# A change to a kernel

A Trainium2 kernel in Tile for eight cores. Each change is traced through the code before it is run; then its result is given, and at the end why.

## The inputs

From the reference program:

~~~python
kernel_name = 'mk_recurrent_d1_jaxref_r8_307a46'
~~~

The reference program's inputs, by name, type and shape, before any split over the cores:

~~~text
L0_attn_x: bfloat16 [2, 2048, 128]
L0_attn_cpe1_w: bfloat16 [128, 1, 3]
L0_attn_cpe1_b: bfloat16 [128]
L0_attn_norm1_g: bfloat16 [128]
L0_attn_norm1_b: bfloat16 [128]
L0_attn_in_w: bfloat16 [128, 128]
L0_attn_in_b: bfloat16 [128]
L0_attn_actp_w: bfloat16 [128, 128]
L0_attn_actp_b: bfloat16 [128]
L0_attn_dwc_w: bfloat16 [128, 1, 3]
L0_attn_dwc_b: bfloat16 [128]
L0_attn_qk_w: bfloat16 [128, 256]
L0_attn_qk_b: bfloat16 [256]
L0_attn_lepe_w: bfloat16 [128, 1, 3]
L0_attn_lepe_b: bfloat16 [128]
L0_attn_out_w: bfloat16 [128, 128]
L0_attn_out_b: bfloat16 [128]
L0_attn_cpe2_w: bfloat16 [128, 1, 3]
L0_attn_cpe2_b: bfloat16 [128]
L0_attn_norm2_g: bfloat16 [128]
L0_attn_norm2_b: bfloat16 [128]
L0_attn_fc1_w: bfloat16 [128, 512]
L0_attn_fc1_b: bfloat16 [512]
L0_attn_fc2_w: bfloat16 [512, 128]
L0_attn_fc2_b: bfloat16 [128]
L0_ffn_Wg: bfloat16 [8, 128]
L0_ffn_W1: bfloat16 [8, 256, 128]
L0_ffn_W2: bfloat16 [8, 256, 128]
L0_ffn_W3: bfloat16 [8, 128, 256]
~~~

## The kernel

This version passes the check below.

~~~python
import contextlib
import numpy as np
import ml_dtypes
import concourse.bass as bass
import concourse.tile as tile
from concourse import mybir
from concourse.libnrt import PhysicalAddress, get_dma_mask_from_physical, logical_to_physical_core_id
BF = mybir.dt.bfloat16
F32 = mybir.dt.float32
ACTF = mybir.ActivationFunctionType
OP = mybir.AluOpType
NB = ml_dtypes.bfloat16
C_ID, C_CEN, C_J = 0, 128, 256
KC = 258
C_HM, C_HM2, C_F9, C_E9, C_P0 = 0, 128, 272, 400, 528
KD = 784
def input_shard_spec():
    return {}
def _const_tables():
    t = np.zeros((128, KC), np.float32)
    u = np.zeros((128, KD), np.float32)
    p = np.arange(128)
    t[:, C_ID:C_ID + 128] = np.eye(128)
    t[:, C_CEN:C_CEN + 128] = np.eye(128) - 1.0 / 128
    t[:, C_J] = 1.0 / 128
    same = (p[:, None] // 8) == (p[None, :] // 8)
    u[:, C_HM:C_HM + 128] = same
    u[:, C_HM2:C_HM2 + 128] = same / 2048.0
    u[:, C_HM2 + 128:C_HM2 + 144] = (p[:, None] // 8 == np.arange(16)[None, :]) / 2048.0
    u[p, C_F9 + p % 8] = 1.0
    u[:, C_E9 + 8] = 1.0
    u[0, C_P0:C_P0 + 128] = 1.0
    u[1, C_P0 + 128:C_P0 + 256] = 1.0
    return t.astype(NB), u.astype(NB)
def _ptabs():
    t = np.zeros((8, 72, 144), np.float32)
    w = np.zeros((8, 3, 520), np.float32)
    for me in range(8):
        for r in range(8):
            if r // 4 != me // 4:
                continue
            for i in range(8):
                t[me, r * 9 + i, i:128:8] = 1.0
            t[me, r * 9 + 8, 128:144] = 1.0
        w[me, 0, :] = 1.0
        w[me, 1, 4] = 1.0 if me % 4 == 0 else 0.0
        w[me, 2, 515] = 1.0 if me % 4 == 3 else 0.0
    return t.astype(NB), w.astype(NB)
def _edge():
    t = np.zeros((8, 128, 5), np.float32)
    for me in range(8):
        l, r = me % 4 == 0, me % 4 == 3
        t[me, :, 0] = 0.0 if l else 1.0
        t[me, :, 1] = 0.0 if r else 1.0
        t[me, :, 2:5] = 1e-5
        if l:
            t[me, 0:4, 2] = 1e35
            t[me, 0:3, 3] = 1e35
        if r:
            t[me, 4:8, 2] = 1e35
            t[me, 125:128, 4] = 1e35
    return t
def kernel(tc, ins, outs):
    nc = tc.nc
    A = lambda k: ins["L0_attn_" + k]
    x_in = A("x")[:, :, :].rearrange("b n c -> (b n) c")
    od = outs[0][:, :, :].rearrange("b n c -> (b n) c")
    c1, c2 = _const_tables()
    t72, tind = _ptabs()
    ctab = nc.inline_tensor(c1, name="ctab")
    dtab = nc.inline_tensor(c2, name="dtab")
    ptab = nc.inline_tensor(t72, name="ptab")
    itab = nc.inline_tensor(tind, name="itab")
    btab = nc.inline_tensor(_edge(), name="btab")
    wscr = nc.dram_tensor("wscr", [8, 512], BF)
    with contextlib.ExitStack() as ctx:
        sb = ctx.enter_context(tc.sbuf_pool(name="sb", bufs=1))
        wk = ctx.enter_context(tc.sbuf_pool(name="wk", bufs=10))
        psb = ctx.enter_context(tc.psum_pool(name="psb", bufs=2))
        pex = ctx.enter_context(tc.psum_pool(name="pex", bufs=2))
        pey = ctx.enter_context(tc.psum_pool(name="pey", bufs=2))
        pacc = ctx.enter_context(tc.psum_pool(name="pacc", bufs=1))
        T = lambda name, shape, dt=BF: sb.tile(shape, dt, name=name)
        V, S, P, G, Y = nc.vector, nc.scalar, nc.tensor, nc.gpsimd, nc.sync
        def ring(pool, tag):
            def alloc(dt=F32):
                n = 512 if dt == F32 else 1024
                return pool.tile([128, n], dt, name="ps_" + tag, tag=tag)
            return alloc
        PB, P1, P2 = ring(psb, "b"), ring(pex, "e"), ring(pey, "f")
        turn = [0]
        def PX(dt=F32):
            turn[0] += 1
            return (P1, P2)[turn[0] % 2](dt)
        wall = T("wall", [128, 8, 768])
        all72 = T("all72", [72, 128])
        every = T("every", [128, 7, 2, 256])
        ctx.enter_context(tc.manual_schedule())
        cc = ctx.enter_context(tc.collective(replica_groups=[list(range(8))], shared_outs=[wall[:], all72[:], every[:]], sems=4))
        xa = T("xa", [128, 2, 2, 128])
        xh = T("xh", [128, 128])
        edge = T("edge", [128, 5], F32)
        pt72 = T("pt72", [72, 144])
        ind = T("ind", [128, 520])
        con = T("con", [128, KC])
        con2 = T("con2", [128, KD])
        wdB = T("wdB", [128, 128, 3])
        inw = T("inw", [128, 128])
        actw = T("actw", [128, 128])
        qkw = T("qkw", [128, 256])
        wg = T("wg", [128, 128])
        w1o = T("w1o", [128, 2, 128])
        w2o = T("w2o", [128, 2, 128])
        w3o = T("w3o", [128, 256])
        outw = T("outw", [128, 128])
        f1w = T("f1w", [128, 512])
        f2w = T("f2w", [128, 4, 128])
        fc1c = T("fc1c", [128, 4])
        f1bc = T("f1bc", [128, 4], F32)
        qk2 = T("qk2", [128, 256])
        fin2 = T("fin2", [128, 2, 128])
        finb = T("finb", [128, 2, 128], F32)
        ones = T("ones", [128, 264])
        hl = T("hl", [128, 128])
        wtok = T("wtok", [128, 4, 128])
        names = [("cpe1_w", 3), ("cpe1_b", 1), ("dwc_w", 3), ("dwc_b", 1), ("norm1_g", 1), ("norm1_b", 1), ("in_b", 1),
                 ("lepe_w", 3), ("cpe2_w", 3), ("actp_b", 1), ("lepe_b", 1), ("out_b", 1), ("cpe2_b", 1), ("norm2_g", 1), ("norm2_b", 1)]
        at, o = {}, 0
        for n, w in names:
            at[n] = (o, w)
            o += w
        prm = T("prm", [128, o])
        prf = T("prf", [128, o], F32)
        col16 = lambda n: prm[:, at[n][0]:at[n][0] + 1]
        col = lambda n: prf[:, at[n][0]:at[n][0] + 1]
        tap = lambda n, k: prf[:, at[n][0] + k:at[n][0] + k + 1]
        def lp(eng, n):
            o, w = at[n]
            src = A(n)[:, :, :].rearrange("c o k -> c (o k)") if w == 3 else A(n)[:].rearrange("(c o) -> c o", o=1)
            eng.dma_start(out=prm[:, o:o + w], in_=src)
        zz = T("zz", [128, 128])
        epsb = T("epsb", [128, 1], F32)
        warm = T("warm", [128, 1], F32)
        V.memset(zz[:], 0.0)
        V.memset(wg[:], 0.0)
        V.memset(epsb[:], 1e-5)
        V.memset(xh[:], 0.0)
        pid = Y.partition_id()
        Y.dma_start(out=xa[:], in_=x_in[bass.ds(pid * 512, 512), :].rearrange("(c p j) d -> p c j d", c=2, j=2))
        S.dma_start(out=con[:], in_=ctab[:, :])
        lp(S, "cpe1_w")
        S.dma_start(out=wg[0:8, :], in_=ins["L0_ffn_Wg"][:, :])
        S.activation(out=warm[:], in_=epsb[:], func=ACTF.Sqrt)
        Y.dma_start(out=xh[0:4, :], in_=x_in[bass.ds((pid * 512 + 4092) % 4096, 4), :])
        Y.dma_start(out=xh[4:8, :], in_=x_in[bass.ds((pid * 512 + 512) % 4096, 4), :])
        for n in ("cpe1_b", "norm1_g", "dwc_w", "dwc_b", "norm1_b", "in_b", "out_b", "lepe_w", "cpe2_w", "cpe2_b", "norm2_g"):
            lp(G, n)
        V.memset(ind[:], 0.0)
        V.memset(qk2[:], 0.0)
        V.memset(qk2[0:2, :], 1.0)
        Y.dma_start(out=w1o[:], in_=ins["L0_ffn_W1"][bass.ds(pid, 1), :, :].rearrange("o (p j) d -> p (o j) d", j=2))
        Y.dma_start(out=edge[:], in_=btab[bass.ds(pid, 1), :, :].rearrange("o p k -> (o p) k"))
        Y.dma_start(out=w2o[:], in_=ins["L0_ffn_W2"][bass.ds(pid, 1), :, :].rearrange("o (p j) d -> p (o j) d", j=2))
        Y.dma_start(out=w3o[:], in_=ins["L0_ffn_W3"][bass.ds(pid, 1), :, :].rearrange("o d h -> (o d) h"))
        Y.dma_start(out=wdB[:].rearrange("p c k -> p (c k)"), in_=A("dwc_w")[:, :, :].rearrange("c o k -> (o) (c k)").broadcast_to([128, 384]))
        Y.dma_start(out=inw[:], in_=A("in_w")[:, :])
        Y.dma_start(out=ind[0:3, :], in_=itab[bass.ds(pid, 1), :, :].rearrange("o p k -> (o p) k"))
        Y.dma_start(out=qkw[:], in_=A("qk_w")[:, :])
        Y.dma_start(out=qk2[0:1, :], in_=A("qk_b")[None, :])
        Y.dma_start(out=con2[:], in_=dtab[:, :])
        Y.dma_start(out=actw[:], in_=A("actp_w")[:, :])
        Y.dma_start(out=pt72[:], in_=ptab[bass.ds(pid, 1), :, :].rearrange("o p k -> (o p) k"))
        lp(Y, "actp_b")
        lp(Y, "lepe_b")
        ident = con[:, C_ID:C_ID + 128]
        cen = con[:, C_CEN:C_CEN + 128]
        half = T("half", [128, 8], F32)
        m1 = T("m1", [128, 1], F32)
        mv = T("mv", [128, 5, 2], F32)
        V.memset(half[:], -0.5)
        V.memset(m1[:], -1.0)
        V.memset(mv[:, 4, :], 1.0)
        V.memset(ones[:], 1.0)
        V.memset(hl[:], 0.0)
        V.memset(wtok[:], 0.0)
        pfs = [pacc.tile([128, 512], F32, name=f"pf{c}") for c in range(2)]
        pfc = [p[:, 0:256] for p in pfs]
        def keep(k):
            for _ in range(k):
                P.matmul(pfc[0][:, 0:128], lhsT=zz[:], rhs=zz[:], start=True, stop=True, skip_group_check=True)
        def diag(D, base, n):
            for k in range(3):
                G.tensor_scalar(out=D[k][:], in0=base, scalar1=tap(n, k), scalar2=1.0, op0=OP.mult, op1=OP.mult)
        D1c, D1, DL, D2c, D2 = ([T(f"{n}{k}", [128, 128]) for k in range(3)] for n in ("D1c", "D1", "DL", "D2c", "D2"))
        keep(30)
        oB = at["lepe_w"][0]
        cx = at["cpe2_w"][0] + 1
        V.tensor_copy(out=prf[:, 0:3:2], in_=prm[:, 0:3:2])
        V.tensor_scalar(out=prf[:, 1:2], in0=prm[:, 1:2], scalar1=1.0, scalar2=None, op0=OP.add)
        for k in range(3):
            V.tensor_scalar(out=D1c[k][:], in0=cen, scalar1=tap("cpe1_w", k), scalar2=None, op0=OP.mult)
            S.activation(out=D1[k][:], in_=ident, func=ACTF.Identity, scale=tap("cpe1_w", k))
        st = T("st", [128, 5, 6], F32)
        for cj in range(4):
            V.bn_stats(out=st[:, cj, :], in_=xa[:, cj // 2, cj % 2, :])
        pxr = PX(BF)
        for cj in range(4):
            P.transpose(pxr[:, cj * 128:(cj + 1) * 128], xa[:, cj // 2, cj % 2, :], ident)
        xr = T("xr", [128, 520])
        S.copy(out=xr[:, 0:256], in_=pxr[:, 0:256])
        pgt = PB(BF)
        P.transpose(pgt[:, 0:128], wg[:], ident)
        P.transpose(pgt[:, 128:256], xh[:], ident)
        S.copy(out=xr[:, 256:512], in_=pxr[:, 256:512])
        wgT = T("wgT", [128, 8])
        S.copy(out=wgT[:], in_=pgt[:, 0:8])
        S.copy(out=xr[:, 512:520], in_=pgt[:, 128:136])
        keep(3)
        pca, pcb = PB(), PB()
        P.matmul(pca[:, 0:256], lhsT=cen, rhs=xr[:, 0:256], start=True, stop=True)
        P.matmul(pcb[:, 0:264], lhsT=cen, rhs=xr[:, 256:520], start=True, stop=True)
        pb = PX()
        P.matmul(pb[:, 8:16], lhsT=cen, rhs=wgT[:], start=True, stop=True)
        P.matmul(pb[:, 0:1], lhsT=cen, rhs=col16("cpe1_b"), start=True, stop=True)
        for cj in range(4):
            V.bn_aggr(out=mv[:, cj, :], in_=st[:, cj, :])
        V.bn_stats(out=st[0:8, 4, :], in_=xh[0:8, :])
        sd = T("sd", [128, 5], F32)
        S.activation(out=sd[:, 0:4], in_=mv[:, 0:4, 1], func=ACTF.Sqrt, bias=epsb[:])
        V.bn_aggr(out=mv[0:8, 4, :], in_=st[0:8, 4, :])
        rsb = T("rsb", [128, 5])
        rs0 = T("rs0", [128, 4], F32)
        xc = T("xc", [128, 520])
        S.copy(out=xc[:, 0:256], in_=pca[:, 0:256])
        with nc.allow_low_precision("scale"):
            V.reciprocal(out=rsb[:, 0:4], in_=sd[:, 0:4])
        S.activation(out=sd[:, 4:5], in_=mv[:, 4:5, 1], func=ACTF.Sqrt, bias=edge[:, 2:3])
        S.copy(out=xc[:, 256:520], in_=pcb[:, 0:264])
        bb = T("bb", [128, 16], F32)
        wgc = T("wgc", [128, 16])
        V.tensor_copy(out=wgc[:, 0:8], in_=pb[:, 8:16])
        V.tensor_copy(out=bb[:, 0:1], in_=pb[:, 0:1])
        V.reciprocal(out=rs0[:], in_=sd[:, 0:4])
        V.tensor_tensor(out=wgc[:, 8:16], in0=pb[:, 8:16], in1=wgc[:, 0:8], op=OP.subtract)
        hf = T("hf", [128, 5], F32)
        V.tensor_scalar(out=hf[:], in0=prm[:, 4:9], scalar1=0.5, scalar2=None, op0=OP.mult)
        keep(4)
        psa, psc = PB(), pfs[1]
        for j in range(2):
            P.matmul(psa[:, 128 * j:128 * j + 128], lhsT=rsb[:, j:j + 1].broadcast_to([128, 128]), rhs=ident, start=True, stop=True)
        for j in range(2):
            P.matmul(psc[:, 128 * j:128 * j + 128], lhsT=rsb[:, 2 + j:3 + j].broadcast_to([128, 128]), rhs=ident, start=True, stop=True)
        with nc.allow_low_precision("scale"):
            V.reciprocal(out=rsb[:, 4:5], in_=sd[:, 4:5])
        P.matmul(psc[:, 256:264], lhsT=rsb[:, 4:5].broadcast_to([128, 128]), rhs=ident[:, 0:8], start=True, stop=True)
        pg = PX()
        for cj in range(4):
            P.matmul(pg[:, cj * 16:cj * 16 + 16], lhsT=xr[:, cj * 128:cj * 128 + 128], rhs=wgc[:], start=True, stop=True)
        xn = T("xn", [128, 520])
        xnv = [xn[:, 4 + 256 * c:260 + 256 * c].rearrange("q (p j) -> q j p", j=2) for c in range(2)]
        v3 = lambda a: a.rearrange("q (j p) -> q j p", j=2)
        V.tensor_tensor(out=xnv[0], in0=v3(xc[:, 0:256]), in1=v3(psa[:, 0:256]), op=OP.mult)
        c1x, c1r = v3(xc[:, 256:512]), v3(psc[:, 0:256])
        V.tensor_tensor(out=xnv[1][:, :, 0:4], in0=c1x[:, :, 0:4], in1=c1r[:, :, 0:4], op=OP.mult)
        for o, c in ((0, 0), (4, 516)):
            V.tensor_tensor(out=xn[:, c:c + 4], in0=xc[:, 512 + o:516 + o], in1=psc[:, 256 + o:260 + o], op=OP.mult)
        V.tensor_tensor(out=xnv[1][:, :, 4:128], in0=c1x[:, :, 4:128], in1=c1r[:, :, 4:128], op=OP.mult)
        lg2 = T("lg2", [128, 4, 16], F32)
        wsum = T("wsum", [128, 1], F32)
        V.tensor_copy(out=lg2[:].rearrange("p a b -> p (a b)"), in_=pg[:, 0:64])
        V.reduce_sum(out=wsum[:], in_=hf[:, 0:3], axis=mybir.AxisListType.X)
        inwk = [T(f"inwk{k}", [128, 128]) for k in range(3)]
        wmine = T("wmine", [128, 768])
        pw12 = PX(BF)
        for j in range(2):
            P.transpose(pw12[:, j * 128:(j + 1) * 128], w1o[:, j, :], ident)
        for j in range(2):
            P.transpose(pw12[:, 256 + j * 128:384 + j * 128], w2o[:, j, :], ident)
        S.copy(out=wmine[:, 0:512], in_=pw12[:, 0:512])
        ch1 = [(1, 262), (263, 256)]
        ycs = T("ycs", [128, 520])
        sq = T("sq", [128, 520])
        py1 = []
        def conv1(ci):
            c0, n = ch1[ci]
            py = PB()
            py1.append(py)
            for k in range(3):
                P.matmul(py[:, 0:n], lhsT=D1c[k][:], rhs=xn[:, c0 - 1 + k:c0 - 1 + k + n], start=(k == 0), stop=(k == 2))
            S.activation(out=sq[:, c0:c0 + n], in_=py[:, 0:n], func=ACTF.Square, bias=bb[:, 0:1])
        conv1(0)
        pbi = PX()
        P.matmul(pbi[:, 0:1], lhsT=inw[:], rhs=col16("norm1_b"), start=True, stop=True)
        V.tensor_tensor(out=bb[:, 1:2], in0=pbi[:, 0:1], in1=col16("in_b"), op=OP.add)
        pw3 = PX(BF)
        w3v = w3o[:].rearrange("d (p j) -> d j p", j=2)
        for j in range(2):
            P.transpose(pw3[:, j * 128:(j + 1) * 128], w3v[:, j, :], ident)
        V.tensor_copy(out=wmine[:, 512:768], in_=pw3[:, 0:256])
        V.tensor_tensor(out=inwk[0][:], in0=inw[:], in1=wdB[:, :, 0], op=OP.mult)
        cc.remote_dma_broadcast_einops(wall[:], wmine[:], remote_sem=cc.sems[0], repeat="R p f -> S p R f")
        cc.wait_inc(cc.sems[0], 16, acquire=[wall[:]])
        conv1(1)
        lg = T("lg", [128, 4, 8], F32)
        srt = T("srt", [128, 4, 8], F32)
        s12 = T("s12", [128, 4], F32)
        dl = T("dl", [128, 4, 8], F32)
        msk = T("msk", [128, 4, 8], F32)
        th = T("th", [128, 4, 8], F32)
        G.tensor_scalar(out=hl[:, 0:1], in0=bb[:, 1:2], scalar1=wsum[:], scalar2=hf[:, 3:4], op0=OP.mult, op1=OP.add)
        G.tensor_scalar(out=hl[:, 1:3], in0=hf[:, 0:3:2], scalar1=bb[:, 1:2], scalar2=-1.0, op0=OP.mult, op1=OP.mult)
        for k in range(1, 3):
            G.tensor_tensor(out=inwk[k][:], in0=inw[:], in1=wdB[:, :, k], op=OP.mult)
        G.tensor_tensor(out=lg[:], in0=lg2[:, :, 0:8], in1=lg2[:, :, 8:16], op=OP.add)
        G.tensor_tensor(out=lg[:], in0=lg[:], in1=rs0[:].unsqueeze(2).broadcast_to([128, 4, 8]), op=OP.mult)
        G.tensor_copy(out=prf[:, oB:oB + 6], in_=prm[:, oB:oB + 6])
        G.tensor_copy(out=prf[:, 3:11], in_=prm[:, 3:11])
        diag(DL, ident, "lepe_w")
        G.tensor_scalar(out=prf[:, cx:cx + 1], in0=prf[:, cx:cx + 1], scalar1=1.0, scalar2=1.0, op0=OP.add, op1=OP.mult)
        xn1 = T("xn1", [128, 520])
        xi = T("xi", [128, 520])
        act = T("act", [128, 520])
        def var_cols(sqt, pc):
            pv = PX()
            for i, (c, a, b) in enumerate(pc):
                P.matmul(pv[:, i:i + 1], lhsT=sqt[:, c:c + 128], rhs=con[:, C_J:C_J + 1], start=True, stop=True)
            return pv
        def spread(rr, pc, alloc):
            pB = alloc()
            o = 0
            for i, (c, a, b) in enumerate(pc):
                P.matmul(pB[:, o:o + b - a], lhsT=rr[:, i:i + 1].broadcast_to([128, 128]), rhs=ident[:, a:b], start=True, stop=True)
                o += b - a
            return pB, o
        pcs = [[(1, 0, 128), (126, 3, 128), (135, 119, 128)], [(263, 0, 125), (388, 0, 3), (391, 0, 128)]]
        sds = [T(f"sd1{ci}", [128, 3], F32) for ci in range(2)]
        rrs = [T(f"rr1{ci}", [128, 3]) for ci in range(2)]
        def ln1_sd(ci):
            pv = var_cols(sq, pcs[ci])
            S.activation(out=sds[ci][:], in_=pv[:, 0:3], func=ACTF.Sqrt, bias=edge[:, 3 + ci:4 + ci])
        def ln1_y(ci):
            c0, n = ch1[ci]
            V.tensor_scalar(out=ycs[:, c0:c0 + n], in0=py1[ci][:, 0:n], scalar1=bb[:, 0:1], scalar2=hf[:, 4:5], op0=OP.add, op1=OP.mult)
        def ln1_rr(ci):
            with nc.allow_low_precision("scale"):
                V.reciprocal(out=rrs[ci][:], in_=sds[ci][:])
        pBs = []
        def ln1_mul(ci):
            c0, n = ch1[ci]
            V.tensor_tensor(out=xn1[:, c0:c0 + n], in0=ycs[:, c0:c0 + n], in1=pBs[ci][:, 0:n], op=OP.mult)
        ch3 = [(3, 258), (261, 256)]
        lep = T("lep", [128, 520])
        sho = T("sho", [128, 520])
        def conv(D, src, ci, p):
            c0, n = ch3[ci]
            for k in range(3):
                P.matmul(p[:, 0:n], lhsT=D[k][:], rhs=src[:, c0 - 1 + k:c0 - 1 + k + n], start=(k == 0), stop=(k == 2))
        def conv_out(p, dst, ci, bias):
            c0, n = ch3[ci]
            S.activation(out=dst[:, c0:c0 + n], in_=p[:, 0:n], func=ACTF.Identity, bias=bias)
        conv(D1, xn, 0, pfs[1])
        ln1_sd(0)
        ln1_y(0)
        keep(2)
        ln1_sd(1)
        ln1_rr(0)
        S.activation(out=warm[:], in_=epsb[:], func=ACTF.Tanh)
        keep(2)
        pBs.append(spread(rrs[0], pcs[0], PX)[0])
        pr6 = PX(BF)
        P.transpose(pr6[:, 0:128], hl[:], ident)
        psh = PB()
        conv(D1, xn, 1, psh)
        ln1_y(1)
        ln1_rr(1)
        xib = T("xib", [128, 128])
        V.tensor_copy(out=xib[:], in_=pr6[:, 0:128])
        ln1_mul(0)
        pBs.append(spread(rrs[1], pcs[1], PX)[0])
        xiv = xi[:, 4:516].rearrange("q (c p j) -> q c j p", c=2, j=2)
        kt = T("kt", [128, 4, 128])
        vt = T("vt", [128, 4, 128])
        chx = [(2, 260), (262, 256)]
        pxs = []
        thx = []
        def xi_mm(ci):
            c0, n = chx[ci]
            px = PX()
            P.matmul(px[:, 0:n], lhsT=xib[:], rhs=ind[:, c0:c0 + n], start=True, stop=False)
            for k in range(3):
                P.matmul(px[:, 0:n], lhsT=inwk[k][:], rhs=xn1[:, c0 - 1 + k:c0 - 1 + k + n], start=False, stop=(k == 2))
            pxs.append(px)
            t = wk.tile([128, 264], BF, name="thx")
            thx.append(t)
            S.activation(out=t[:, 0:n], in_=px[:, 0:n], func=ACTF.Tanh)
        def xi_mul(ci):
            c0, n = chx[ci]
            V.scalar_tensor_tensor(out=xi[:, c0:c0 + n], in0=thx[ci][:, 0:n], scalar=1.0, in1=pxs[ci][:, 0:n], op0=OP.add, op1=OP.mult)
            c = 2 if ci == 0 else 516
            G.tensor_scalar(out=xi[:, c:c + 2], in0=xi[:, c:c + 2], scalar1=edge[:, ci:ci + 1], scalar2=1.0, op0=OP.mult, op1=OP.mult)
        V.tensor_tensor(out=bb[:, 11:12], in0=col16("cpe1_b"), in1=col16("out_b"), op=OP.add)
        conv_out(psh, sho, 1, bb[:, 11:12])
        xi_mm(0)
        ln1_mul(1)
        for cj in range(4):
            V.max(out=srt[:, cj, :], in_=lg[:, cj, :])
        xi_mul(0)
        xi_mm(1)
        V.tensor_tensor(out=s12[:], in0=srt[:, :, 0], in1=srt[:, :, 1], op=OP.add)
        V.tensor_tensor(out=msk[:], in0=lg[:], in1=srt[:, :, 1:2].broadcast_to([128, 4, 8]), op=OP.is_ge)
        xi_mul(1)
        V.scalar_tensor_tensor(out=dl[:], in0=s12[:].unsqueeze(2).broadcast_to([128, 4, 8]), scalar=-0.5, in1=lg[:], op0=OP.mult, op1=OP.add)
        conv_out(pfs[1], sho, 0, bb[:, 11:12])
        diag(D2c, cen, "cpe2_w")
        diag(D2, ident, "cpe2_w")
        G.tensor_copy(out=prf[:, oB + 6:oB + 11], in_=prm[:, oB + 6:oB + 11])
        for c in (3, 516):
            G.tensor_scalar(out=sho[:, c:c + 1], in0=sho[:, c:c + 1], scalar1=edge[:, c // 516:c // 516 + 1], scalar2=1.0, op0=OP.mult, op1=OP.mult)
        pks = []
        ek = T("ek", [128, 512])
        ktf = kt[:].rearrange("p a b -> p (a b)")
        vtf = vt[:].rearrange("p a b -> p (a b)")
        def k_mm(c):
            pk = PX()
            for j in range(2):
                o = j * 128
                P.matmul(pk[:, o:o + 128], lhsT=xiv[:, c, j, :], rhs=qkw[:, 128:256], start=True, stop=False)
                P.matmul(pk[:, o:o + 128], lhsT=ones[:, 0:128], rhs=qk2[:, 128:256], start=False, stop=True)
            pks.append(pk)
            S.activation(out=ek[:, 256 * c:256 * c + 256], in_=pk[:, 0:256], func=ACTF.Exp, bias=m1[:])
        def k_out(c):
            V.scalar_tensor_tensor(out=ktf[:, 256 * c:256 * c + 256], in0=ek[:, 256 * c:256 * c + 256], scalar=1.0, in1=pks[c][:, 0:256], op0=OP.min, op1=OP.max)
        pvt = PB(BF)
        pw = PX(BF)
        wT = T("wT", [128, 512])
        wB = T("wB", [128, 8, 512])
        def v_tr(c):
            for j in range(2):
                P.transpose(pvt[:, (2 * c + j) * 128:(2 * c + j + 1) * 128], xiv[:, c, j, :], ident)
        k_mm(0)
        S.activation(out=th[:], in_=dl[:], func=ACTF.Tanh)
        k_mm(1)
        k_out(0)
        V.scalar_tensor_tensor(out=wtok[:, :, 0:8], in0=th[:], scalar=1.0, in1=msk[:], op0=OP.add, op1=OP.mult)
        for c in range(2):
            v_tr(c)
        k_out(1)
        V.tensor_copy(out=vtf[:], in_=pvt[:, 0:512])
        xo = xn[:, 4:516]
        xws = [T(f"xw{e}", [128, 512]) for e in range(8)]
        def xw_p(e):
            p = P2()
            P.matmul(p[:], lhsT=con2[:, C_P0 + 128 * e:C_P0 + 128 * e + 128], rhs=wT[:], start=True, stop=True)
            V.tensor_tensor(out=xws[e][:], in0=xo, in1=p[:], op=OP.mult)
        q = T("q", [128, 520])
        def q_mm(ci, pq):
            c0, n = ch3[ci]
            P.matmul(pq[:, 0:n], lhsT=qkw[:, 0:128], rhs=xi[:, c0:c0 + n], start=True, stop=False)
            P.matmul(pq[:, 0:n], lhsT=qk2[:, 0:128], rhs=ones[:, 0:n], start=False, stop=True)
            eq = wk.tile([128, 264], BF, name="eq")
            S.activation(out=eq[:, 0:n], in_=pq[:, 0:n], func=ACTF.Exp, bias=m1[:])
            return lambda: V.scalar_tensor_tensor(out=q[:, c0:c0 + n], in0=eq[:, 0:n], scalar=1.0, in1=pq[:, 0:n], op0=OP.min, op1=OP.max)
        ggs = {}
        s1s = {}
        def p1(i):
            e, j = i // 2, i % 2
            p = P1()
            P.matmul(p[:], lhsT=wall[:, e, j * 128:(j + 1) * 128], rhs=xo, start=True, stop=True)
            s1s[i] = wk.tile([128, 512], BF, name="s1")
            S.activation(out=s1s[i][:], in_=p[:], func=ACTF.Silu)
        q0 = q_mm(0, PB())
        q1 = q_mm(1, pfs[1])
        for cj in range(4):
            P.transpose(pw[:, cj * 128:(cj + 1) * 128], wtok[:, cj, :], ident)
        S.mul(out=wT[:].rearrange("e (c p j) -> e c j p", c=2, j=2), in_=pw[:, 0:512].rearrange("e (c j p) -> e c j p", c=2, j=2), mul=0.25)
        for e in range(1, 8):
            Y.dma_start(out=wB[:, e, :], in_=wT[e:e + 1, :].unsqueeze(1).broadcast_to([1, 128, 512]))
        lp(Y, "norm2_b")
        Y.dma_start(out=outw[:], in_=A("out_w")[:, :])
        Y.dma_start(out=f1w[:], in_=A("fc1_w")[:, :])
        Y.dma_start(out=fc1c[:], in_=A("fc1_b")[:].rearrange("(k p) -> p k", p=128))
        Y.dma_start(out=f2w[:], in_=A("fc2_w")[:, :].rearrange("(k p) d -> p k d", p=128))
        Y.dma_start(out=fin2[:, 0, :], in_=A("cpe2_b")[None, :].broadcast_to([128, 128]))
        Y.dma_start(out=fin2[:, 1, :], in_=A("fc2_b")[None, :].broadcast_to([128, 128]))
        q0()
        q1()
        pkv = P1()
        pc9 = pfs[0][:, 256:384]
        for cj in range(4):
            P.matmul(pkv[:, 0:128], lhsT=vt[:, cj, :], rhs=kt[:, cj, :], start=(cj == 0), stop=(cj == 3))
        for cj in range(4):
            P.matmul(pc9, lhsT=con2[:, C_E9:C_E9 + 128], rhs=kt[:, cj, :], start=(cj == 0), stop=False, skip_group_check=True)
        kvm = T("kvm", [128, 128])
        V.tensor_tensor(out=kvm[:], in0=pkv[:, 0:128], in1=con2[:, C_HM:C_HM + 128], op=OP.mult)
        p1(0)
        P.matmul(pc9, lhsT=con2[:, C_F9:C_F9 + 128], rhs=kvm[:], start=False, stop=True, skip_group_check=True)
        xw_p(0)
        mine9 = T("mine9", [9, 128])
        V.tensor_copy(out=mine9[:], in_=pfs[0][0:9, 256:384])
        cc.remote_dma_broadcast_einops(all72[:], mine9[:], remote_sem=cc.sems[1], repeat="R p f -> S (R p) f")
        cc.wait_inc(cc.sems[1], 16, acquire=[all72[:]])
        p1(1)
        pls = [PB(), PB()]
        conv(DL, xi, 0, pls[0])
        conv_out(pls[0], lep, 0, col("lepe_b"))
        def xw(e, eng):
            eng.tensor_tensor(out=xws[e][:], in0=xo, in1=wB[:, e, :], op=OP.mult)
        def p2(i, cs=(0, 1)):
            e, j = i // 2, i % 2
            a, b = 256 * cs[0], 256 * cs[-1] + 256
            p = P2()
            P.matmul(p[:, 0:b - a], lhsT=wall[:, e, 256 + j * 128:384 + j * 128], rhs=xws[e][:, a:b], start=True, stop=True)
            if i not in ggs:
                ggs[i] = wk.tile([128, 512], BF, name="gg")
            return lambda: V.tensor_tensor(out=ggs[i][:, a:b], in0=s1s[i][:, a:b], in1=p[:, 0:b - a], op=OP.mult)
        def pf_mm(i, cs=(0, 1)):
            e, j = i // 2, i % 2
            gv = ggs[i][:].rearrange("q (c p j) -> q c j p", c=2, j=2)
            for c, t in [(c, t) for c in cs for t in range(2)]:
                P.matmul(pfc[c][:, t * 128:t * 128 + 128], lhsT=gv[:, c, t, :], rhs=wall[:, e, 512 + j * 128:640 + j * 128],
                         start=(i == 0 and t == 0), stop=(i == 15), skip_group_check=True)
        ahead = [3]
        def step(i, more=1):
            p2(i)()
            if i > 1:
                pf_mm(i - 2)
            for _ in range(more):
                if ahead[0] < 16:
                    p1(ahead[0])
                    ahead[0] += 1
        kvb = T("kvb", [128, 144])
        a3 = T("a3", [128, 520])
        x2 = T("x2", [128, 520])
        qz = T("qz", [128, 520])
        xcs = T("xcs", [128, 512])
        sq2 = T("sq2", [128, 512])
        xn2 = T("xn2", [128, 512])
        hT = T("hT", [128, 2, 2, 2, 256])
        pcd = [[(3, 0), (131, 0), (133, 126)], [(261, 0), (389, 0)]]
        def act_mm(ci):
            c0, n = ch3[ci]
            pa = PB()
            P.matmul(pa[:, 0:n], lhsT=actw[:], rhs=xn1[:, c0:c0 + n], start=True, stop=True)
            S.activation(out=act[:, c0:c0 + n], in_=pa[:, 0:n], func=ACTF.Silu, bias=bb[:, 2:3], scale=2.0)
        rze = T("rze", [128, 5, 128])
        dn = T("dn", [128, 80], F32)
        rz = T("rz", [128, 80])
        def den_mm():
            pd = PB()
            for i, (c, a) in enumerate(pcd[0] + pcd[1]):
                P.matmul(pd[:, 16 * i:16 * i + 16], lhsT=q[:, c:c + 128], rhs=kvb[:, 128:144], start=True, stop=True)
            V.tensor_scalar(out=dn[:], in0=pd[:, 0:80], scalar1=1e-6, scalar2=None, op0=OP.add)
            with nc.allow_low_precision("scale"):
                V.reciprocal(out=rz[:], in_=dn[:])
        def den_out():
            S.copy(out=rze[:].rearrange("p m (h d) -> p (m h) d", d=8), in_=rz[:].unsqueeze(2).broadcast_to([128, 80, 8]))
        def scale_q(ci):
            c0, n = ch3[ci]
            pz = PB()
            o = 0
            for i, (c, a) in enumerate(pcd[ci]):
                P.matmul(pz[:, o:o + 128 - a], lhsT=rze[:, 3 * ci + i, :], rhs=ident[:, a:128], start=True, stop=True)
                o += 128 - a
            V.tensor_tensor(out=qz[:, c0:c0 + n], in0=q[:, c0:c0 + n], in1=pz[:, 0:n], op=OP.mult)
        def lepe_attn(ci):
            c0, n = ch3[ci]
            pl = PB()
            P.matmul(pl[:, 0:n], lhsT=ident, rhs=lep[:, c0:c0 + n], start=True, stop=False)
            P.matmul(pl[:, 0:n], lhsT=kvb[:, 0:128], rhs=qz[:, c0:c0 + n], start=False, stop=True)
            V.tensor_tensor(out=a3[:, c0:c0 + n], in0=act[:, c0:c0 + n], in1=pl[:, 0:n], op=OP.mult)
        def out_proj(ci):
            c0, n = ch3[ci]
            p = PB()
            P.matmul(p[:, 0:n], lhsT=outw[:], rhs=a3[:, c0:c0 + n], start=True, stop=True)
            V.tensor_tensor(out=x2[:, c0:c0 + n], in0=sho[:, c0:c0 + n], in1=p[:, 0:n], op=OP.add)
        def conv2():
            pys = [PB(), PB()]
            for c in range(2):
                for k in range(3):
                    P.matmul(pys[c][:, 0:256], lhsT=D2c[k][:], rhs=x2[:, 3 + 256 * c + k:3 + 256 * c + k + 256], start=(k == 0), stop=(k == 2))
            for func, dst in ((ACTF.Square, sq2), (ACTF.Identity, xcs)):
                for c in range(2):
                    S.activation(out=dst[:, 256 * c:256 * c + 256], in_=pys[c][:, 0:256], func=func, bias=bb[:, 3:4])
        rr2 = {}
        pc2 = [[(256 * c, 0, 128), (256 * c + 128, 0, 128)] for c in range(2)]
        def ln2a():
            pv = PB()
            for i in range(4):
                P.matmul(pv[:, i:i + 1], lhsT=sq2[:, 128 * i:128 * i + 128], rhs=con[:, C_J:C_J + 1], start=True, stop=True)
            vv = T("vv", [128, 4], F32)
            V.tensor_scalar(out=vv[:], in0=pv[:, 0:4], scalar1=1e-5, scalar2=None, op0=OP.add)
            for c in range(2):
                rr2[c] = T(f"rr2{c}", [128, 2])
                G.tensor_tensor(out=rr2[c][:], in0=vv[:, 2 * c:2 * c + 2], in1=half[:, 0:2], op=OP.pow)
        def ln2b(c):
            pB, o = spread(rr2[c], pc2[c], PB)
            V.tensor_tensor(out=xn2[:, 256 * c:256 * c + 256], in0=xcs[:, 256 * c:256 * c + 256], in1=pB[:, 0:256], op=OP.mult)
        f1g = T("f1g", [128, 512])
        phs = {}
        psos = []
        def f1bias():
            p = PB()
            for k in range(4):
                P.matmul(p[:, k:k + 1], lhsT=f1w[:, k * 128:(k + 1) * 128], rhs=col16("norm2_b"), start=True, stop=True)
            V.tensor_tensor(out=f1bc[:], in0=p[:, 0:4], in1=fc1c[:], op=OP.add)
        def fc1(c, h, alloc):
            ph = alloc()
            phs[c, h] = ph
            for i in range(2):
                k = 2 * h + i
                P.matmul(ph[:, 256 * i:256 * i + 256], lhsT=f1g[:, k * 128:(k + 1) * 128], rhs=xn2[:, 256 * c:256 * c + 256], start=True, stop=True)
        def gelu(c, h):
            for i in range(2):
                k = 2 * h + i
                S.activation(out=hT[:, c, h, i, :], in_=phs[c, h][:, 256 * i:256 * i + 256], func=ACTF.Gelu, bias=f1bc[:, k:k + 1])
        tg = T("tg", [128, 512])
        so = T("so", [128, 512])
        ob = T("ob", [128, 512])
        def s_pre(c, alloc):
            psos.append(alloc())
            pso = psos[c]
            for j in range(2):
                o = pso[:, j * 128:(j + 1) * 128]
                for k in range(3):
                    b0 = 3 + 256 * c + k
                    P.matmul(o, lhsT=x2[:, b0:b0 + 256].rearrange("q (p j) -> q j p", j=2)[:, j, :], rhs=D2[k][:], start=(j == 0 and k == 0), stop=False, skip_group_check=True)
        def s_post(c):
            pso = psos[c]
            for k in range(4):
                for j in range(2):
                    P.matmul(pso[:, j * 128:(j + 1) * 128], lhsT=hT[:, c, k // 2, k % 2, :].rearrange("q (p j) -> q j p", j=2)[:, j, :], rhs=f2w[:, k, :],
                             start=False, stop=(k == 3), skip_group_check=True)
        def s_out(c):
            V.tensor_tensor(out=so[:, 256 * c:256 * c + 256], in0=finb[:].rearrange("p j d -> p (j d)"), in1=psos[c][:, 0:256], op=OP.add)
        def send(c):
            (Y, S)[c].dma_start(out=od[256 * c:256 * c + 256, :].rearrange("(p j) d -> p j d", j=2),
                        in_=ob[:, 256 * c:256 * c + 256].rearrange("p (j d) -> p j d", j=2))
            for arm in tc.SwitchCoreId([mybir.EngineType.Pool, mybir.EngineType.SP], n=128):
                r = arm.logical % 8
                base = arm.logical - r
                phys = [logical_to_physical_core_id(base + i, arm.node_id_4) for i in range(8)]
                if r:
                    to = PhysicalAddress.from_phys(phys[0], node_id=arm.node_id_4)
                    cc.remote_dma(every[:, r - 1, c, :], ob[:, 256 * c:256 * c + 256], remote_sem=cc.sems[2 + c],
                                  pid=to.pnc, routing_id=to.rid,
                                  dma_engine_mask=get_dma_mask_from_physical(phys[r], phys[0]))
                else:
                    inc = sum(bin(get_dma_mask_from_physical(phys[i], phys[0])).count("1") for i in range(1, 8))
                    cc.wait_inc(cc.sems[2 + c], inc, acquire=[every[:, :, c, :]])
                    Y.dma_start(out=od[512:4096, :].rearrange("(r c p j) d -> c p r (j d)", c=2, j=2, r=7)[c], in_=every[:, :, c, :])
        def fin(c):
            h = slice(256 * c, 256 * c + 256)
            tmp = wk.tile([128, 256], BF, name="tmp")
            us = wk.tile([128, 256], BF, name="us")
            S.activation(out=tg[:, h], in_=pfc[c], func=(ACTF.Tanh, ACTF.Silu)[c], scale=(1.0, 2.0)[c])
            last = lambda: V.tensor_tensor(out=ob[:, h], in0=tmp[:], in1=xa[:, c, :, :].rearrange("p j d -> p (j d)"), op=OP.add)
            if c == 0:
                return (lambda: V.tensor_tensor(out=us[:], in0=so[:, h], in1=pfc[c], op=OP.mult),
                        lambda: V.scalar_tensor_tensor(out=tmp[:], in0=tg[:, h], scalar=1.0, in1=us[:], op0=OP.add, op1=OP.mult), last)
            return (lambda: V.tensor_tensor(out=tmp[:], in0=tg[:, h], in1=so[:, h], op=OP.mult), last)
        xw(1, G)
        xw(2, G)
        xw(3, G)
        pb2 = pfs[0][:, 384:386]
        P.matmul(pb2[:, 0:1], lhsT=actw[:], rhs=col16("norm1_b"), start=True, stop=True)
        P.matmul(pb2[:, 1:2], lhsT=cen, rhs=col16("cpe2_b"), start=True, stop=True)
        p2(0)()
        p2(1)()
        p1(2)
        conv(DL, xi, 1, pls[1])
        conv_out(pls[1], lep, 1, col("lepe_b"))
        S.activation(out=bb[:, 2:3], in_=pb2[:, 0:1], func=ACTF.Identity, bias=col("actp_b"))
        S.copy(out=bb[:, 3:4], in_=pb2[:, 1:2])
        p1(3)
        pe = PB()
        P.matmul(pe[:, 0:144], lhsT=all72[:], rhs=pt72[:], start=True, stop=True)
        V.tensor_tensor(out=kvb[:], in0=pe[:, 0:144], in1=con2[:, C_HM2:C_HM2 + 144], op=OP.mult)
        p1(4)
        ahead[0] = 5
        den_mm()
        act_mm(0)
        den_out()
        step(2)
        step(3)
        g4 = p2(4)
        scale_q(0)
        scale_q(1)
        g4()
        pf_mm(2)
        act_mm(1)
        p1(7)
        p1(8)
        ahead[0] = 9
        for c in (3, 516):
            G.tensor_scalar(out=act[:, c:c + 1], in0=act[:, c:c + 1], scalar1=edge[:, c // 516:c // 516 + 1], scalar2=1.0, op0=OP.mult, op1=OP.mult)
        for e in range(4, 8):
            xw(e, G)
        for j in range(2):
            G.tensor_tensor(out=finb[:, j, :], in0=fin2[:, 0, :], in1=fin2[:, 1, :], op=OP.add)
        lepe_attn(0)
        lepe_attn(1)
        step(5, 2)
        out_proj(0)
        out_proj(1)
        step(6)
        f1bias()
        conv2()
        G.tensor_scalar(out=f1g[:], in0=f1w[:], scalar1=col("norm2_g"), scalar2=1.0, op0=OP.mult, op1=OP.mult)
        step(7, 0)
        step(8)
        ln2a()
        step(9, 2)
        step(10)
        ln2b(0)
        ln2b(1)
        step(11)
        fc1(0, 0, PB)
        fc1(0, 1, PB)
        gelu(0, 0)
        gelu(0, 1)
        step(12)
        s_pre(0, P1)
        fc1(1, 0, P1)
        p2(13, (0,))()
        p2(14, (0,))()
        pf_mm(11)
        pf_mm(12)
        fc1(1, 1, PB)
        gelu(1, 0)
        gelu(1, 1)
        p2(15, (0,))()
        s_pre(1, PB)
        p2(13, (1,))()
        s_post(0)
        s_out(0)
        pf_mm(13, (0,))
        pf_mm(14, (0,))
        pf_mm(15, (0,))
        p2(14, (1,))()
        f0 = fin(0)
        f0[0]()
        f0[1]()
        s_post(1)
        p2(15, (1,))()
        f0[2]()
        send(0)
        pf_mm(13, (1,))
        s_out(1)
        pf_mm(14, (1,))
        pf_mm(15, (1,))
        for f in fin(1):
            f()
        send(1)
~~~

## The check

Each version is built for the chip and then run in the instruction-level simulator with its race detector on. The run must end, and the outputs must be finite and agree with the reference within bounds. A version can fail by a data race, a semaphore race, a deadlock, NaN or inf, wrong values, a read of memory that it has not written, or a refusal by the build. The simulator fills memory that was never written with NaN and refuses most reads of bytes that still belong to an earlier tile. Tile gives a tile its slot at its first write; tiles of one tag take their slots in the order in which the code first writes them, while other ready work may be reordered; a deadlock over slots is found when the kernel is built.

## Change 1, to the kernel above

~~~diff
--- before.py
+++ after.py
@@ -47,18 +47,18 @@
         w[me, 2, 515] = 1.0 if me % 4 == 3 else 0.0
     return t.astype(NB), w.astype(NB)
 def _edge():
-    t = np.zeros((8, 128, 5), np.float32)
+    t = np.zeros((8, 128, 13), np.float32)
     for me in range(8):
         l, r = me % 4 == 0, me % 4 == 3
         t[me, :, 0] = 0.0 if l else 1.0
         t[me, :, 1] = 0.0 if r else 1.0
-        t[me, :, 2:5] = 1e-5
+        t[me, :, 3:5] = 1e-5
         if l:
-            t[me, 0:4, 2] = 1e35
             t[me, 0:3, 3] = 1e35
         if r:
-            t[me, 4:8, 2] = 1e35
             t[me, 125:128, 4] = 1e35
+        for i in range(8):
+            t[me, i, 5 + i] = 0.0 if (l if i < 4 else r) else 1.0
     return t
 def kernel(tc, ins, outs):
     nc = tc.nc
@@ -99,7 +99,7 @@
         cc = ctx.enter_context(tc.collective(replica_groups=[list(range(8))], shared_outs=[wall[:], all72[:], every[:]], sems=4))
         xa = T("xa", [128, 2, 2, 128])
         xh = T("xh", [128, 128])
-        edge = T("edge", [128, 5], F32)
+        edge = T("edge", [128, 13], F32)
         pt72 = T("pt72", [72, 144])
         ind = T("ind", [128, 520])
         con = T("con", [128, KC])
@@ -148,18 +148,19 @@
         pid = Y.partition_id()
         Y.dma_start(out=xa[:], in_=x_in[bass.ds(pid * 512, 512), :].rearrange("(c p j) d -> p c j d", c=2, j=2))
         S.dma_start(out=con[:], in_=ctab[:, :])
+        spid = S.partition_id()
+        S.dma_start(out=xh[0:4, :], in_=x_in[bass.ds((spid * 512 + 4092) % 4096, 4), :])
         lp(S, "cpe1_w")
         S.dma_start(out=wg[0:8, :], in_=ins["L0_ffn_Wg"][:, :])
         S.activation(out=warm[:], in_=epsb[:], func=ACTF.Sqrt)
-        Y.dma_start(out=xh[0:4, :], in_=x_in[bass.ds((pid * 512 + 4092) % 4096, 4), :])
         Y.dma_start(out=xh[4:8, :], in_=x_in[bass.ds((pid * 512 + 512) % 4096, 4), :])
+        Y.dma_start(out=edge[:], in_=btab[bass.ds(pid, 1), :, :].rearrange("o p k -> (o p) k"))
         for n in ("cpe1_b", "norm1_g", "dwc_w", "dwc_b", "norm1_b", "in_b", "out_b", "lepe_w", "cpe2_w", "cpe2_b", "norm2_g"):
             lp(G, n)
         V.memset(ind[:], 0.0)
         V.memset(qk2[:], 0.0)
         V.memset(qk2[0:2, :], 1.0)
         Y.dma_start(out=w1o[:], in_=ins["L0_ffn_W1"][bass.ds(pid, 1), :, :].rearrange("o (p j) d -> p (o j) d", j=2))
-        Y.dma_start(out=edge[:], in_=btab[bass.ds(pid, 1), :, :].rearrange("o p k -> (o p) k"))
         Y.dma_start(out=w2o[:], in_=ins["L0_ffn_W2"][bass.ds(pid, 1), :, :].rearrange("o (p j) d -> p (o j) d", j=2))
         Y.dma_start(out=w3o[:], in_=ins["L0_ffn_W3"][bass.ds(pid, 1), :, :].rearrange("o d h -> (o d) h"))
         Y.dma_start(out=wdB[:].rearrange("p c k -> p (c k)"), in_=A("dwc_w")[:, :, :].rearrange("c o k -> (o) (c k)").broadcast_to([128, 384]))
@@ -201,73 +202,75 @@
             V.tensor_scalar(out=D1c[k][:], in0=cen, scalar1=tap("cpe1_w", k), scalar2=None, op0=OP.mult)
             S.activation(out=D1[k][:], in_=ident, func=ACTF.Identity, scale=tap("cpe1_w", k))
         st = T("st", [128, 5, 6], F32)
-        for cj in range(4):
-            V.bn_stats(out=st[:, cj, :], in_=xa[:, cj // 2, cj % 2, :])
-        pxr = PX(BF)
-        for cj in range(4):
-            P.transpose(pxr[:, cj * 128:(cj + 1) * 128], xa[:, cj // 2, cj % 2, :], ident)
+        sd = T("sd", [128, 5], F32)
+        rsb = T("rsb", [128, 5])
+        rs0 = T("rs0", [128, 4], F32)
+        stats = lambda cj: V.bn_stats(out=st[:, cj, :], in_=xa[:, cj // 2, cj % 2, :])
+        aggr = lambda cj: V.bn_aggr(out=mv[:, cj, :], in_=st[:, cj, :])
+        stats(0)
+        stats(1)
+        stats(2)
+        aggr(0)
+        aggr(1)
+        stats(3)
+        V.bn_stats(out=st[0:8, 4, :], in_=xh[0:8, :])
+        aggr(2)
+        aggr(3)
+        V.bn_aggr(out=mv[0:8, 4, :], in_=st[0:8, 4, :])
         xr = T("xr", [128, 520])
-        S.copy(out=xr[:, 0:256], in_=pxr[:, 0:256])
+        for c in range(2):
+            pxr = PX(BF)
+            for j in range(2):
+                P.transpose(pxr[:, j * 128:(j + 1) * 128], xa[:, c, j, :], ident)
+            S.copy(out=xr[:, 256 * c:256 * c + 256], in_=pxr[:, 0:256])
         pgt = PB(BF)
         P.transpose(pgt[:, 0:128], wg[:], ident)
         P.transpose(pgt[:, 128:256], xh[:], ident)
-        S.copy(out=xr[:, 256:512], in_=pxr[:, 256:512])
+        S.activation(out=sd[:, 0:2], in_=mv[:, 0:2, 1], func=ACTF.Sqrt, bias=epsb[:])
         wgT = T("wgT", [128, 8])
+        S.copy(out=xr[:, 512:520], in_=pgt[:, 128:136])
         S.copy(out=wgT[:], in_=pgt[:, 0:8])
-        S.copy(out=xr[:, 512:520], in_=pgt[:, 128:136])
-        keep(3)
+        keep(2)
         pca, pcb = PB(), PB()
         P.matmul(pca[:, 0:256], lhsT=cen, rhs=xr[:, 0:256], start=True, stop=True)
+        xc = T("xc", [128, 520])
+        S.copy(out=xc[:, 0:256], in_=pca[:, 0:256])
+        S.activation(out=sd[:, 2:5], in_=mv[:, 2:5, 1], func=ACTF.Sqrt, bias=epsb[:])
         P.matmul(pcb[:, 0:264], lhsT=cen, rhs=xr[:, 256:520], start=True, stop=True)
+        S.copy(out=xc[:, 256:520], in_=pcb[:, 0:264])
         pb = PX()
         P.matmul(pb[:, 8:16], lhsT=cen, rhs=wgT[:], start=True, stop=True)
         P.matmul(pb[:, 0:1], lhsT=cen, rhs=col16("cpe1_b"), start=True, stop=True)
-        for cj in range(4):
-            V.bn_aggr(out=mv[:, cj, :], in_=st[:, cj, :])
-        V.bn_stats(out=st[0:8, 4, :], in_=xh[0:8, :])
-        sd = T("sd", [128, 5], F32)
-        S.activation(out=sd[:, 0:4], in_=mv[:, 0:4, 1], func=ACTF.Sqrt, bias=epsb[:])
-        V.bn_aggr(out=mv[0:8, 4, :], in_=st[0:8, 4, :])
-        rsb = T("rsb", [128, 5])
-        rs0 = T("rs0", [128, 4], F32)
-        xc = T("xc", [128, 520])
-        S.copy(out=xc[:, 0:256], in_=pca[:, 0:256])
+        idh = T("idh", [128, 8])
         with nc.allow_low_precision("scale"):
-            V.reciprocal(out=rsb[:, 0:4], in_=sd[:, 0:4])
-        S.activation(out=sd[:, 4:5], in_=mv[:, 4:5, 1], func=ACTF.Sqrt, bias=edge[:, 2:3])
-        S.copy(out=xc[:, 256:520], in_=pcb[:, 0:264])
-        bb = T("bb", [128, 16], F32)
-        wgc = T("wgc", [128, 16])
-        V.tensor_copy(out=wgc[:, 0:8], in_=pb[:, 8:16])
-        V.tensor_copy(out=bb[:, 0:1], in_=pb[:, 0:1])
-        V.reciprocal(out=rs0[:], in_=sd[:, 0:4])
-        V.tensor_tensor(out=wgc[:, 8:16], in0=pb[:, 8:16], in1=wgc[:, 0:8], op=OP.subtract)
-        hf = T("hf", [128, 5], F32)
-        V.tensor_scalar(out=hf[:], in0=prm[:, 4:9], scalar1=0.5, scalar2=None, op0=OP.mult)
-        keep(4)
-        psa, psc = PB(), pfs[1]
+            V.reciprocal(out=rsb[:, 0:2], in_=sd[:, 0:2])
+            V.tensor_copy(out=idh[:], in_=edge[:, 5:13])
+            V.reciprocal(out=rsb[:, 2:5], in_=sd[:, 2:5])
+        keep(3)
+        psa, psc = pfs[1], PB()
         for j in range(2):
             P.matmul(psa[:, 128 * j:128 * j + 128], lhsT=rsb[:, j:j + 1].broadcast_to([128, 128]), rhs=ident, start=True, stop=True)
+        P.matmul(psc[:, 256:264], lhsT=rsb[:, 4:5].broadcast_to([128, 128]), rhs=idh[:], start=True, stop=True)
         for j in range(2):
             P.matmul(psc[:, 128 * j:128 * j + 128], lhsT=rsb[:, 2 + j:3 + j].broadcast_to([128, 128]), rhs=ident, start=True, stop=True)
-        with nc.allow_low_precision("scale"):
-            V.reciprocal(out=rsb[:, 4:5], in_=sd[:, 4:5])
-        P.matmul(psc[:, 256:264], lhsT=rsb[:, 4:5].broadcast_to([128, 128]), rhs=ident[:, 0:8], start=True, stop=True)
-        pg = PX()
-        for cj in range(4):
-            P.matmul(pg[:, cj * 16:cj * 16 + 16], lhsT=xr[:, cj * 128:cj * 128 + 128], rhs=wgc[:], start=True, stop=True)
-        xn = T("xn", [128, 520])
+        xn = T("xn", [128, 1032])
         xnv = [xn[:, 4 + 256 * c:260 + 256 * c].rearrange("q (p j) -> q j p", j=2) for c in range(2)]
         v3 = lambda a: a.rearrange("q (j p) -> q j p", j=2)
         V.tensor_tensor(out=xnv[0], in0=v3(xc[:, 0:256]), in1=v3(psa[:, 0:256]), op=OP.mult)
         c1x, c1r = v3(xc[:, 256:512]), v3(psc[:, 0:256])
+        h4 = lambda a: a.rearrange("q (h k) -> q h k", h=2)
+        V.tensor_tensor(out=xn[:].rearrange("q (h k) -> q h k", h=2)[:, :, 0:4], in0=h4(xc[:, 512:520]), in1=h4(psc[:, 256:264]), op=OP.mult)
         V.tensor_tensor(out=xnv[1][:, :, 0:4], in0=c1x[:, :, 0:4], in1=c1r[:, :, 0:4], op=OP.mult)
-        for o, c in ((0, 0), (4, 516)):
-            V.tensor_tensor(out=xn[:, c:c + 4], in0=xc[:, 512 + o:516 + o], in1=psc[:, 256 + o:260 + o], op=OP.mult)
         V.tensor_tensor(out=xnv[1][:, :, 4:128], in0=c1x[:, :, 4:128], in1=c1r[:, :, 4:128], op=OP.mult)
-        lg2 = T("lg2", [128, 4, 16], F32)
+        bb = T("bb", [128, 16], F32)
+        wgc = T("wgc", [128, 16])
+        V.tensor_copy(out=bb[:, 0:1], in_=pb[:, 0:1])
+        V.tensor_copy(out=wgc[:, 0:8], in_=pb[:, 8:16])
+        hf = T("hf", [128, 5], F32)
+        V.tensor_scalar(out=hf[:], in0=prm[:, 4:9], scalar1=0.5, scalar2=None, op0=OP.mult)
+        V.tensor_tensor(out=wgc[:, 8:16], in0=pb[:, 8:16], in1=wgc[:, 0:8], op=OP.subtract)
+        V.reciprocal(out=rs0[:], in_=sd[:, 0:4])
         wsum = T("wsum", [128, 1], F32)
-        V.tensor_copy(out=lg2[:].rearrange("p a b -> p (a b)"), in_=pg[:, 0:64])
         V.reduce_sum(out=wsum[:], in_=hf[:, 0:3], axis=mybir.AxisListType.X)
         inwk = [T(f"inwk{k}", [128, 128]) for k in range(3)]
         wmine = T("wmine", [128, 768])
@@ -301,6 +304,10 @@
         cc.remote_dma_broadcast_einops(wall[:], wmine[:], remote_sem=cc.sems[0], repeat="R p f -> S p R f")
         cc.wait_inc(cc.sems[0], 16, acquire=[wall[:]])
         conv1(1)
+        pg = PX()
+        for cj in range(4):
+            P.matmul(pg[:, cj * 16:cj * 16 + 16], lhsT=xr[:, cj * 128:cj * 128 + 128], rhs=wgc[:], start=True, stop=True)
+        lg2 = T("lg2", [128, 4, 16], F32)
         lg = T("lg", [128, 4, 8], F32)
         srt = T("srt", [128, 4, 8], F32)
         s12 = T("s12", [128, 4], F32)
@@ -361,6 +368,7 @@
         conv(D1, xn, 0, pfs[1])
         ln1_sd(0)
         ln1_y(0)
+        V.tensor_copy(out=lg2[:].rearrange("p a b -> p (a b)"), in_=pg[:, 0:64])
         keep(2)
         ln1_sd(1)
         ln1_rr(0)
@@ -451,7 +459,7 @@
         def xw_p(e):
             p = P2()
             P.matmul(p[:], lhsT=con2[:, C_P0 + 128 * e:C_P0 + 128 * e + 128], rhs=wT[:], start=True, stop=True)
-            V.tensor_tensor(out=xws[e][:], in0=xo, in1=p[:], op=OP.mult)
+            return lambda: V.tensor_tensor(out=xws[e][:], in0=xo, in1=p[:], op=OP.mult)
         q = T("q", [128, 520])
         def q_mm(ci, pq):
             c0, n = ch3[ci]
@@ -492,13 +500,14 @@
             P.matmul(pc9, lhsT=con2[:, C_E9:C_E9 + 128], rhs=kt[:, cj, :], start=(cj == 0), stop=False, skip_group_check=True)
         kvm = T("kvm", [128, 128])
         V.tensor_tensor(out=kvm[:], in0=pkv[:, 0:128], in1=con2[:, C_HM:C_HM + 128], op=OP.mult)
+        xw0 = xw_p(0)
+        P.matmul(pc9, lhsT=con2[:, C_F9:C_F9 + 128], rhs=kvm[:], start=False, stop=True, skip_group_check=True)
         p1(0)
-        P.matmul(pc9, lhsT=con2[:, C_F9:C_F9 + 128], rhs=kvm[:], start=False, stop=True, skip_group_check=True)
-        xw_p(0)
         mine9 = T("mine9", [9, 128])
         V.tensor_copy(out=mine9[:], in_=pfs[0][0:9, 256:384])
         cc.remote_dma_broadcast_einops(all72[:], mine9[:], remote_sem=cc.sems[1], repeat="R p f -> S (R p) f")
         cc.wait_inc(cc.sems[1], 16, acquire=[all72[:]])
+        xw0()
         p1(1)
         pls = [PB(), PB()]
         conv(DL, xi, 0, pls[0])
@@ -675,9 +684,9 @@
         pe = PB()
         P.matmul(pe[:, 0:144], lhsT=all72[:], rhs=pt72[:], start=True, stop=True)
         V.tensor_tensor(out=kvb[:], in0=pe[:, 0:144], in1=con2[:, C_HM2:C_HM2 + 144], op=OP.mult)
+        den_mm()
         p1(4)
         ahead[0] = 5
-        den_mm()
         act_mm(0)
         den_out()
         step(2)
~~~

### Trace

1. The hunks, in order.
 - `_edge`: 13 columns. Column 2 is now zero, and columns 5 to 12 hold a masked 8x8 identity.
 - `edge` tile: [128, 13] F32.
 - DMAs: the `xh[0:4]` load moves to the scalar queue with its own `spid`, and the `edge` load comes earlier.
 - Stage one: `bn_stats`/`bn_aggr` are interleaved, and `pxr` becomes two PX tiles. `sd` is filled as 0:2 and 2:5, and `idh` is new. `psa` moves to `pfs[1]` and `psc` to PB. `xn` widens to 1032. The `pg` matmuls, the `lg2` tile and its copy leave this place.
 - After `conv1(1)`: the `pg` matmuls and the `lg2` declaration.
 - After `ln1_y(0)`: `V.tensor_copy(out=lg2..., in_=pg[:, 0:64])`.
 - `xw_p` returns a lambda; `xw0` runs after the `mine9` exchange, and `p1(0)` follows the last `pc9` matmul.
 - `den_mm()` goes ahead of `p1(4)`.

2. Halo mask. Before, a variance bias of 1e35 made the reciprocal nearly zero. Now `psc[:, 256:264]` is `rsb[:, 4:5]` broadcast as lhsT against `idh`, so out[m, n] = sum over k of rsb[k, 4] * idh[k, n]. Row i below 8 holds only column i, and rows 8 and above are zero, so the sum is rsb[n, 4] times 0 or 1. Is rsb finite on rows 8 to 127? `V.memset(mv[:, 4, :], 1.0)` precedes the aggregate, so sd there is about 1. The zero in edge column 2 loses its only reader, since the Sqrt with `edge[:, 2:3]` is removed. This step closes on the memset.

3. `idh` is written by `V.tensor_copy(out=idh[:], in_=edge[:, 5:13])` before the matmul that reads it, and `edge` comes whole from its DMA of 13 columns. `xh` is cleared by `V.memset(xh[:], 0.0)` before both loads, and 0:4 and 4:8 are disjoint rows, so moving one load to another queue leaves no overlapping writes. `spid` is taken from the queue that uses it.

4. Shape of `xn`: the view `"q (h k) -> q h k", h=2` of 1032 gives k = 516, so [:, :, 0:4] is columns 0:4 and 516:520. The inputs 512:520 of xc and 256:264 of psc split into 4 + 4. These are the same destinations as the removed loop. Later reads stay below 520. The columns are all covered: 0:4, 4:260, 260:516, 516:520. The op has one PSUM input, which VectorE allows.

5. PB slots. The order is pgt s0, pca s1, pcb s0, psc s1, py0 s0, py1 s1, psh s0. pcb needs the two ScalarE copies out of pgt, both ahead in ScalarE's list. psc needs `S.copy(out=xc[:, 0:256]...)`, also ahead. py1 needs the VectorE multiplies from psc, which do not depend on py1. psh needs `ln1_y(0)`, written before. No cycle appears. `psa` on `pfs[1]` is last read by the first xn multiply, well before `conv(D1, xn, 0, pfs[1])`.

6. PX turns. pxr0 is P2, pxr1 P1, pb P2, pw12 P1, pbi P2, pw3 P1, pg P2 (turn 7), pv0 P1, pv1 P2, pB0 P1, pr6 P2, pB1 P1, px0 P2, px1 P1. In P2 the slots run pxr0 s0, pb s1, pbi s0, pg s1, pv1 s0, and pr6 likely s1. Then pr6 needs the `lg2` copy out of pg. That copy stands after `ln1_y(0)` on VectorE and waits only for pg's matmuls. `pw` takes turn 15 (P2), pk0 is P1 and pk1 is P2, each after a reader that precedes it. No slot cycle follows from the parity change.

7. Who writes `lg2` before its first read? The execution order after `conv1(1)` is:
 - `pg = PX()` and four matmuls of 16 columns into pg[:, 0:64];
 - `lg2 = T("lg2", [128, 4, 16], F32)`, a declaration only;
 - the GpSimd block: `hl`, `inwk`, then `G.tensor_tensor(out=lg[:], in0=lg2[:, :, 0:8], in1=lg2[:, :, 8:16], op=OP.add)`;
 - function definitions, then `conv(D1, xn, 0, pfs[1])`, `ln1_sd(0)`, `ln1_y(0)`;
 - only then `V.tensor_copy(out=lg2[:]..., in_=pg[:, 0:64])`.
 Could the GpSimd add sit inside a function called later? It stands at kernel level, beside the `inwk` loop, and no hunk moves it. The diff's hunk around the new `pg` ends at `s12`, just above this block.

8. Could the dependency tracking rescue that order? Dependencies follow the order in which accesses are traced. The add is traced first, so it has no producer. The later copy is a write after a read: VectorE waits for GpSimd, never the reverse. `lg2` has no memset and no other writer, and its 64 floats per partition have received nothing when GpSimd reads them. The tile also gets its slot only at a first write, so at this read it has no written bytes behind it. Before the change the copy stood ahead of `wsum`, long before the add; removing it removed the write the add depended on.

9. What the fault feeds: `lg` is then multiplied by `rs0` and goes to `V.max`, `msk`, `dl` and `wtok`, hence into gate weights for every token. With a NaN fill it would spread, but the unwritten read itself comes before that. It occurs on every core and every schedule.

10. Remaining places. `xw0`: the matmul into P2 is followed by the VectorE multiply after the `mine9` copy, and its `xws[0]` is first read by `p2(0)` later, so it is written in time. `p1(0)` reads `wall` and `xo`, both ready. `den_mm()` reads `kvb[:, 128:144]`, written just above it; pd comes in the PB ring behind pe, whose reader is that same kvb multiply. These close.

11. Weighing. The slot rings, halo mask and moved DMAs hold together. The only fault found is certain: GpSimd reads `lg2` before any instruction has written it. The build may also object to a tile without a slot, and NaN would follow if the read were let through, but the root and first event is the read of unwritten memory. The forecast is a failure of that kind.

Verdict before the run: it reads memory that it has not written, or goes out of bounds (chance of passing: 4 in 100).

### Result

The version read memory that it had not written, or went out of bounds.

~~~text
concourse.bass_interp.WorkerFailure: Worker process crashed during simulation: 1 (exit code 1), 2 (exit code 1), 3 (exit code 1), 4 (exit code 1), 8 (exit code 1)
Worker 1 raised RuntimeError: Attempt to read data for sbuf tensor lg2_366 (id: 77) accessed memory that's uninitialized
(The other workers' errors are in this exception's `raised`, and on stderr.)
~~~

## Trying a fix

Steps 7 and 8 found this. Worker 1's message names `lg2_366` (id 77), the SBUF tile the GpSimd add reads before `V.tensor_copy` fills it. The add must follow that copy; moving both `lg` operations below it keeps the copy's new place after `ln1_y(0)`.

~~~diff
--- before.py
+++ after.py
@@ -319,6 +319,4 @@
         for k in range(1, 3):
             G.tensor_tensor(out=inwk[k][:], in0=inw[:], in1=wdB[:, :, k], op=OP.mult)
-        G.tensor_tensor(out=lg[:], in0=lg2[:, :, 0:8], in1=lg2[:, :, 8:16], op=OP.add)
-        G.tensor_tensor(out=lg[:], in0=lg[:], in1=rs0[:].unsqueeze(2).broadcast_to([128, 4, 8]), op=OP.mult)
         G.tensor_copy(out=prf[:, oB:oB + 6], in_=prm[:, oB:oB + 6])
         G.tensor_copy(out=prf[:, 3:11], in_=prm[:, 3:11])
@@ -370,4 +368,6 @@
         ln1_y(0)
         V.tensor_copy(out=lg2[:].rearrange("p a b -> p (a b)"), in_=pg[:, 0:64])
+        G.tensor_tensor(out=lg[:], in0=lg2[:, :, 0:8], in1=lg2[:, :, 8:16], op=OP.add)
+        G.tensor_tensor(out=lg[:], in0=lg[:], in1=rs0[:].unsqueeze(2).broadcast_to([128, 4, 8]), op=OP.mult)
         keep(2)
         ln1_sd(1)
~~~

The add now depends on the VectorE copy, and `V.max`, the first outside reader of `lg`, still stands later. No tile or PSUM slot is added. The copy waits only for the `pg` matmuls, and `pr6` needs `hl`, which GpSimd now computes ahead of the moved lines, so no cycle is seen. The remaining risk is a second fault, in the moved loads or the rings, that the early stop hid. Chance of passing: 87 in 100.

The patched version passed the check.

The run confirms that the read of unwritten `lg2` is gone and that behind it was no second fault that the check finds; the patched version was not run on a chip. The patch cures the fault. It gives up the early start of the two `lg` operations, which now follow the DL `diag` on GpSimd. By the code, filling the tile ahead of the add's old place would also mend it. No run tested the change's other hunks alone.

## Why change 1 failed

Dependencies are taken in the order in which the code issues accesses, so a read traced ahead of its tile's only write waits for nothing. Before the change the copy stood directly before `V.reduce_sum(out=wsum[:], ...)`, ahead of the add. By the code, and not by a run, the values on a chip would be wrong too: `srt`, `msk`, `dl` and the gate weights `wtok` would come from leftover SBUF bytes.

The trace in hindsight. The verdict before the run was right. Step 7 decided it by listing the accesses to `lg2` in code order, and step 8 closed the escape by showing that the late copy can only wait for the add.

Step 6 has one false clause: that the copy after `ln1_y(0)` "waits only for pg's matmuls". As step 8 says, in the failing version it also waits for the GpSimd add that reads `lg2` ahead of it. The add does not depend on `pr6`, so this wait closes no slot cycle. The turns in step 6 hold on a recount: turns 8 to 11 are pv0 P1, pv1 P2, pB0 P1, pr6 P2.

That steps 5 and 6 find no slot cycle is supported by the patched version passing, since it keeps the same allocations.

To carry over. When a change moves a write that fills a tile to a later place, list every read of that tile in code order, on other engines too, and check that each still follows a write of the bytes it reads.
